# A change to a kernel

A Trainium2 kernel in raw Bass. Each change is traced through the code before it is run; then its result is given, and at the end why.

## The inputs

From the reference program:

~~~python
kernel_name = 'mk_audio_tower_d1_tok_audfeat1024_r4_b6c59b'
~~~

The reference program's inputs, by name, type and shape:

~~~text
x: float32 [8, 750, 256]
L0_attn_bind_key: float32 [256]
L0_attn_unbind_key: float32 [256]
L0_attn_gate: float32 [1]
L0_attn_decay: float32 []
L0_ffn_integration_weight: float32 [256]
L0_ffn_mu: float32 [256]
L0_ffn_router_w1: float32 [256, 64]
L0_ffn_router_b1: float32 [64]
L0_ffn_router_w2: float32 [64, 8]
L0_ffn_router_b2: float32 [8]
L0_ffn_halt_w1: float32 [256, 64]
L0_ffn_halt_b1: float32 [64]
L0_ffn_halt_w2: float32 [64, 1]
L0_ffn_halt_b2: float32 [1]
L0_ffn_expert_w1: float32 [8, 512, 64]
L0_ffn_expert_b1: float32 [8, 64]
L0_ffn_expert_w2: float32 [8, 64, 768]
L0_ffn_expert_b2: float32 [8, 768]
L0_ffn_shared_w1: float32 [512, 64]
L0_ffn_shared_b1: float32 [64]
L0_ffn_shared_w2: float32 [64, 768]
L0_ffn_shared_b2: float32 [768]
L0_ffn_shared_weight: float32 []
L0_ffn_refine_w1: float32 [256, 512]
L0_ffn_refine_b1: float32 [512]
L0_ffn_refine_w2: float32 [512, 256]
L0_ffn_refine_b2: float32 [256]
~~~

## The kernel

This version passes the check below. Parts that the changes do not touch are left out, as marked.

~~~python
import concourse.bass as bass
from concourse import mybir
from contextlib import ExitStack
P = 128
BATCH, SEQ, D = 8, 750, 256
SEG, DIL = 256, 2
NS = -(-SEQ // SEG)
NT = BATCH * NS
TAIL = (SEQ - (NS - 1) * SEG + DIL - 1) // DIL
E, HID, REF = 8, 64, 512
KD = D // P
EC = E * HID // P
PC = EC - 1
ORDER = [1, 2, 3, 4, 5, 6, 0, 7]
REP, NREP = 36, 4
MR = (NREP - 1) * REP + E
BR = 3
LN_EPS = 1e-5
_KEPT = [[("ident", P), ("part", 6), ("decay", 1), ("gate", 1), ("sw", 1), ("b1r", 1),
          ("w2r", E), ("b2r", E), ("mu", D), ("iw", D), ("rb2", D), ("w2h", 1), ("b1e", EC), ("b1s", 1),
          ("rb1", REF // P), ("hb2", 1), ("w1r", KD * HID)],
         [("w1s", 2 * KD * P), ("w1e", 2 * KD * E * HID)],
         [("r1", KD * REF)]]
_STAGED = [[("bind", KD * D), ("unbind", KD * D)],
           [("expand", EC * P), ("w2a", 3 * 3 * D), ("w2b", 3 * 3 * D)],
           [("r2", REF // P * D), ("w2e", PC * 3 * D)]]
_ALL = sum(_KEPT + _STAGED, [])
def _columns(groups):
    return sum(n for group in groups for _, n in group)
def _offsets():
    at, out = 0, {}
    for name, n in _ALL:
        out[name] = (at, n)
        at += n
    return out
OFF = _offsets()
NKEPT, NSTAGED = _columns(_KEPT), _columns(_STAGED)
TAN, RB = BR * BR * D, BR * D
NWORK = NS * (TAN + RB) + 2 * BR * D + 2 * BR * D + 2 * D
class Tile:
    def __init__(self, b, s, low=None):
        self.b, self.s = b, s
        self.n = b * NS + s
        self.low = self.n if low is None else low
    def at(self, k):
        q, s = divmod(self.s + k, NS)
        return Tile(self.b + q, s, self.low + k)
    def exists(self):
        return not isinstance(self.n, int) or 0 <= self.n < NT
def passed(eng, sem, tile, back=0, per=1, step=None):
    step = per if step is None else step
    if tile.low - back < 0:
        assert isinstance(tile.n, int)
        return
    eng.wait_ge(sem, (tile.n - back) * per + step)
PARTS = [slice(0, 2), slice(2, EC)]
ENDS = [slice(0, HID), slice(HID, P)]
def audio_layer(nc, x, params, out):
    fp32, f32r, bf16 = mybir.dt.float32, mybir.dt.float32r, mybir.dt.bfloat16
    u32 = mybir.dt.uint32
    ALU, ACT, AX = mybir.AluOpType, mybir.ActivationFunctionType, mybir.AxisListType
    ctx = ExitStack()
    with ctx:
        def sb(name, shape, dt=fp32):
            return ctx.enter_context(nc.sbuf_tensor(name, shape, dt))
        def ps(name, cols):
            return ctx.enter_context(nc.psum_tensor(name, [P, cols], fp32))
        def sem(name):
            return ctx.enter_context(nc.semaphore(name))
        par = sb("par", [P, NKEPT])
        work = sb("work", [P, NWORK])
        def pv(name, rows=P):
            a, n = OFF[name]
            return par[0:rows, a:a + n]
        def staged(name, rows=P):
            a, n = OFF[name]
            return work[0:rows, a - NKEPT:a - NKEPT + n]
        ident = pv("ident")
# ... lines 79 to 85 left out
        r2 = [sb(f"r2_{w}", [P, REF // P, D], f32r) for w in ("hi", "lo")]
        SK = HID + 2
# ... lines 88 to 102 left out
        w0 = NS * TAN
        rb = [work[:, w0 + s * RB:w0 + (s + 1) * RB].rearrange("p (j d) -> p j d", j=BR)
              for s in range(NS)]
        w0 += NS * RB
        pq = work[:, w0:w0 + 2 * BR * D].rearrange("p (j a d) -> p j a d", j=BR, a=2)
        w0 += 2 * BR * D
        gw = work[:, w0:w0 + BR * D].rearrange("p (j d) -> p j d", j=BR)
        w0 += BR * D
        sp2 = work[:, w0:w0 + BR * D].rearrange("p (j d) -> p j d", j=BR)
        w0 += BR * D
        acc = work[:, w0:w0 + 2 * D].rearrange("p (a d) -> p a d", a=2)
        assert w0 + 2 * D == NWORK
        spare = work[:, NSTAGED:NSTAGED + 3 * 3 * D]
        assert NSTAGED + 3 * 3 * D <= NWORK
        xa = [sb(f"xa{s}", [P, D]) for s in range(NS)]
        xT = sb("xT", [P, KD, P])
        sc = sb("sc", [P, P])
        smx = sb("smx", [P, NS])
        nmx = sb("nmx", [P, NS])
        ex = sb("ex", [P, P])
        esum = sb("esum", [P, NS])
        rinv = sb("rinv", [P, 1])
        eT = sb("eT", [P, P])
        h = sb("h", [P, D])
        st = sb("st", [P, 6])
# ... lines 128 to 173 left out
        x2T = sb("x2T", [P, KD, P])
        rg = sb("rg", [P, REF // P, P])
        rgp = [sb(f"rg_{w}", [P, REF // P, P], f32r) for w in ("hi", "lo")]
        yt = sb("yt", [P, D])
        y = [sb(f"y{s}", [P, D]) for s in range(NS)]
        ctl = [ps("ctl0", 1024), ps("ctl1", 1024)]
        refined = ctl[0][:, 3 * D:4 * D]
        pa = ps("pa", 512)
        pb = ps("pb", 512)
        cd = ps("cd", 1024)
        pc, pd = cd[:, 0:512], cd[:, 512:1024]
        par_in = [sem(f"par_in{i}") for i in range(len(_KEPT))]
        stage_in = [sem(f"stage_in{i}") for i in range(len(_STAGED))]
        x_in = [sem(f"x_in{s}") for s in range(NS)]
        y_out = [sem(f"y_out{s}") for s in range(NS)]
        pad_zero, set_dve, set_act, set_pe, set_pool = (
            sem(n) for n in ("pad_zero", "set_dve", "set_act", "set_pe", "set_pool"))
        dve_link = sem("dve_link")
        (xT_ps, score_ps, eT_ps, att_ps, xnT_ps, retr_ps, xfT_ps, rh_ps, lg_ps, mT_ps, me_ps, s1_ps, e1_ps,
         halt1_ps, u1_ps, x1T_ps, s2_ps, e2_ps, halt2_ps, u2_ps, x2T_ps, rl1_ps, rl2_ps) = (
            sem(n) for n in ("xT_ps score_ps eT_ps att_ps xnT_ps retr_ps xfT_ps rh_ps lg_ps mT_ps me_ps s1_ps "
                             "e1_ps halt1_ps u1_ps x1T_ps s2_ps e2_ps halt2_ps u2_ps x2T_ps rl1_ps rl2_ps").split())
        (xT_sb, ex_sb, eT_sb, xfT_sb, rh_sb, tw_sb, mT_sb, me_sb, s1_sb, e1_sb, th1_sb, u1_sb, x1T_sb, s2_sb,
         e2_sb, th2_sb, u2_sb, x2T_sb, rg_sb, sp1_sb, sp2_sb, gh1_sb, gh2_sb,
         rgh_sb, eb1_sb, eb2_sb) = (
            sem(n) for n in ("xT_sb ex_sb eT_sb xfT_sb rh_sb tw_sb mT_sb me_sb s1_sb e1_sb th1_sb u1_sb x1T_sb "
                             "s2_sb e2_sb th2_sb u2_sb x2T_sb rg_sb sp1_sb sp2_sb gh1_sb gh2_sb rgh_sb eb1_sb eb2_sb").split())
        (smax_v, mv1_v, xn_v, scan_v, mv2_v, xf_v, dif_v, mask_v, hm1_v, x1_v, hm2_v,
         x2_v, y_v, gl1_v, gl2_v, pq1_v, sl1_v, sl2_v, en1_v, en2_v) = (
            sem(n) for n in ("smax_v mv1_v xn_v scan_v mv2_v xf_v dif_v mask_v hm1_v x1_v hm2_v "
                             "x2_v y_v gl1_v gl2_v pq1_v sl1_v sl2_v en1_v en2_v").split())
        vpe1_g, rs1_g, hx_g, vpe2_g, rs2_g, u0_g, bs_g, base_g, hl1_g, hl2_g, u1_g, rgl_g = (
            sem(n) for n in "vpe1_g rs1_g hx_g vpe2_g rs2_g u0_g bs_g base_g hl1_g hl2_g u1_g rgl_g".split())
        block = ctx.enter_context(nc.Block())
        def pairs(tile, j, c):
            return mexp[tile.s][:, :, :].rearrange("p (c j) m -> p j c m", j=2)[:, j, c, :]
        def run(slot):
            for t in range(-2, NT + 3):
                slot(Tile(t // NS, t % NS))
        @block.sync
        def _(sp):
            def load(groups, i, dst, first, done):
                a = _columns(groups[0:i])
                z = a + _columns(groups[i:i + 1])
                sp.dma_start(dst[:, a:z], params[:, first + a:first + z]).then_inc(done[i], 16)
            x_pairs = x.rearrange("(r two) d -> r (two d)", two=DIL)
            load(_STAGED, 0, work, NKEPT, stage_in)
            load(_KEPT, 0, par, 0, par_in)
            for s in range(2):
                sp.dma_start(xa[s][:, :], x_pairs[s * P:(s + 1) * P, 0:D]).then_inc(x_in[s], 16)
            load(_STAGED, 1, work, NKEPT, stage_in)
            load(_STAGED, 2, work, NKEPT, stage_in)
            load(_KEPT, 1, par, 0, par_in)
            load(_KEPT, 2, par, 0, par_in)
            sp.wait_ge(pad_zero, 1)
            def slot(t):
                z, o = t.at(3), t.at(-3)
                if z.exists() and z.low > 1:
                    rows = TAIL if z.s == NS - 1 else P
                    passed(sp, att_ps, z, back=NS)
                    src = x_pairs[bass.ds(z.b * (SEQ // DIL) + z.s * P, rows), 0:D]
                    sp.dma_start(xa[z.s][0:rows, :], src).then_inc(x_in[z.s], 16)
                if o.exists():
                    passed(sp, y_v, o)
                    sp.dma_start(out[bass.ds(o.n * P, P), :], y[o.s][:, :]).then_inc(y_out[o.s], 16)
            run(slot)
            for s in range(NS):
                sp.wait_ge(y_out[s], 16 * BATCH)
        @block.gpsimd
        def _(pool):
            TT = nc.gpsimd.tensor_tensor
# ... lines 245 to 250 left out
            def mask_lo(tile, j, done, gl_v, read, back):
                passed(pool, gl_v, tile)
                passed(pool, me_sb, tile, per=2, step=j + 1)
                passed(pool, read, tile, back=back, per=BR, step=j + 2)
                for c in [slice(0, 2), slice(2, PC)] if j == 0 else [slice(0, PC)]:
                    TT(hm[1][:, j, c, :], gl[:, c, :], pairs(tile, j, c), ALU.mult).then_inc(done, 1)
            def slot(t):
                f, n, m, o = t.at(1), t.at(-1), t.at(-2), t.at(-3)
                if t.exists():
                    for j in range(2):
                        mask_lo(t, j, hl1_g, gl1_v, *((u2_ps, 2) if m.exists() else (u1_ps, 1)))
                if o.exists():
                    passed(pool, rgh_sb, o)
                    passed(pool, rl2_ps, o, back=1)
                    TT(rgp[1][:, :, :], rg[:, :, :], rgp[0][:, :, :].bitcast(fp32), ALU.subtract).then_inc(rgl_g, 1)
                if f.exists():
                    passed(pool, mv1_v, f)
                    TT(vpe1[:, :], mv1[:, 1:2], eps_t[:, :], ALU.add).then_inc(vpe1_g, 1)
                    passed(pool, vpe1_g, f)
                    TT(rs1[:, :], vpe1[:, :], mhalf_t[:, :], ALU.pow).then_inc(rs1_g, 1)
                    passed(pool, xn_v, f)
                    passed(pool, mv2_v, f, back=1)
                    TT(hx[:, :], h[:, :], xn[:, :], ALU.add).then_inc(hx_g, 1)
                if m.exists():
                    passed(pool, x1_v, m)
                    passed(pool, x2_v, m, back=1)
                    TT(u1[:, :], x1[m.s][:, :], pv("mu"), ALU.subtract).then_inc(u1_g, 1)
                if t.exists():
                    passed(pool, y_v, t, back=NS)
                    TT(base[t.s][:, :], h2[:, :], xf[t.s][:, :], ALU.add).then_inc(bs_g, 1)
                    passed(pool, bs_g, t)
                    TT(base[t.s][:, :], base[t.s][:, :], ib[:, :], ALU.add).then_inc(base_g, 1)
                if n.exists():
                    after = (u1_ps, -1) if t.exists() else (u2_ps, 1)
                    mask_lo(n, 0, hl2_g, gl2_v, *after)
                if f.exists():
                    passed(pool, mv2_v, f)
                    TT(vpe2[:, :], mv2[:, 1:2], eps_t[:, :], ALU.add).then_inc(vpe2_g, 1)
                    passed(pool, vpe2_g, f)
                    TT(rs2[:, :], vpe2[:, :], mhalf_t[:, :], ALU.pow).then_inc(rs2_g, 1)
                if n.exists():
                    mask_lo(n, 1, hl2_g, gl2_v, *after)
                if f.exists():
                    passed(pool, xf_v, f)
                    passed(pool, x1_v, f, back=NS)
                    TT(u0[f.s][:, :], xf[f.s][:, :], pv("mu"), ALU.subtract).then_inc(u0_g, 1)
                    if f.low == 0:
                        pool.wait_ge(stage_in[2], 16)
                        pool.wait_ge(set_act, 3)
                        for name, w in (("r2", r2), ("w2e", w2e)):
                            flat = [p[:, :, :].rearrange("p c m -> p (c m)") for p in w]
                            last = TT(flat[1], staged(name), flat[0].bitcast(fp32), ALU.subtract)
                        last.then_inc(set_pool, 1)
            run(slot)
        @block.tensor
        def _(pe):
# ... lines 307 to 313 left out
            pe.wait_ge(par_in[0], 16)
            def hidden(dst, rows, w, chunks, rhs, nk, done=None):
                for c in chunks:
                    for q in range(nk):
                        last = mm(dst[0:rows, c * P:(c + 1) * P], w[:, q, c, :], rhs[:, q, :],
                                  start=(q == 0), stop=(q == nk - 1))
                if done is not None:
                    last.then_inc(done, 1)
            def shared_control(dst, sa, sb, done, ncols):
                for a in range(0, ncols, 512):
                    z = min(ncols, a + 512)
                    mm(dst[:, a:z], sa[:, :], w2sa[:, a:z], start=True, stop=False)
                    last = mm(dst[:, a:z], sb[:, :], w2sb[:, a:z], start=False, stop=True)
                last.then_inc(done, 1)
            def spans(ncols):
                return [(a, min(ncols, a + 512)) for a in range(0, ncols, 512)]
            def expert_hi(dst, j, tile, hi_v, a, z):
                for c in range(PC):
                    if j == 0 and a == 0 and c == 2:
                        passed(pe, hi_v, tile, per=3, step=2)
                    for i in range(2):
                        mm(dst[:, a:z], hm[0][:, j, c, :], w2e[i][:, c, a:z], start=(c == 0 and i == 0), stop=False)
            def expert_end(dst, j, tile, end_v, ncols):
                passed(pe, end_v, tile, per=2, step=j + 1)
                for a, z in spans(ncols):
                    mm(dst[:, a:z], hm[0][:, j, PC, :], w2a[:, 1 + j, a:z], start=False, stop=False)
            def expert_lo(dst, j, tile, lo_g, end_sb, done, ncols):
                rows = MR if j == 0 else P
                passed(pe, lo_g, tile, per=3, step=2 * j + 1)
                for a, z in spans(ncols):
                    for c in range(PC):
                        if j == 0 and a == 0 and c == 2:
                            passed(pe, lo_g, tile, per=3, step=2)
                        mm(dst[:, a:z], hm[1][:, j, c, :], w2e[0][:, c, a:z], start=False, stop=False)
                passed(pe, end_sb, tile, per=2, step=j + 1)
                for a, z in spans(ncols):
                    last = mm(dst[:, a:z], end[tile.s][0:rows, j, :], w2b[0:rows, 1 + j, a:z], start=False, stop=True)
                last.then_inc(done, 1)
            def expert_control(dst, j, tile, hi_v, end_v, lo_g, end_sb, done, ncols):
                for a, z in spans(ncols):
                    expert_hi(dst, j, tile, hi_v, a, z)
                expert_end(dst, j, tile, end_v, ncols)
                expert_lo(dst, j, tile, lo_g, end_sb, done, ncols)
            def slot(t):
                z, f, n, m, o = t.at(2), t.at(1), t.at(-1), t.at(-2), t.at(-3)
                if t.exists():
                    passed(pe, s1_sb, t)
                    mm(pb[:, 0:1], sh1[:, :], pv("w2h"), start=True, stop=True).then_inc(halt1_ps, 1)
                    passed(pe, mT_sb, t)
                    both = maskT[:, :, :].rearrange("e j m -> e (j m)")
                    for c in range(EC):
                        last = mm(cd[:, 2 * c * P:2 * (c + 1) * P], expandb[:, c, :], both, start=True, stop=True)
                        if c % 2:
                            last.then_inc(me_ps, 1)
# ... lines 368 to 371 left out
                    if m.exists():
                        passed(pe, u2_sb, m, per=BR, step=2)
                    else:
                        passed(pe, u1_sb, t, back=1, per=BR)
                    shared_control(ctl[0], sa1, sb1, u1_ps, 2 * D)
                if o.exists():
                    hidden(ctl[1][:, 512:1024], P, r1, range(EC // 2, EC), x2T, KD, rl1_ps)
                if f.exists():
                    passed(pe, ex_sb, f)
                    if t.exists():
                        passed(pe, me_sb, t, per=2, step=1)
                    else:
                        passed(pe, xT_sb, f)
                    nc.tensor.transpose(pc[:, 0:P], ex[:, :], ident).then_inc(eT_ps, 1)
                if t.exists():
                    if t.low == 0:
                        pe.wait_ge(set_pool, 3)
                    passed(pe, hm1_v, t, per=3, step=1)
                    if m.exists():
                        passed(pe, u2_sb, m, per=BR)
                    else:
                        passed(pe, u1_sb, t, back=1, per=BR, step=2)
                    expert_control(ctl[1], 0, t, hm1_v, en1_v, hl1_g, eb1_sb, u1_ps, 2 * D)
                if f.exists():
                    passed(pe, eT_sb, f)
                    if t.exists():
                        passed(pe, me_sb, t, per=2)
                    else:
                        passed(pe, smax_v, f)
                    mm(pd[:, 0:D], eT[:, :], xa[f.s][:, :], start=True, stop=True).then_inc(att_ps, 1)
                if t.exists():
                    passed(pe, hm1_v, t, per=3)
                    passed(pe, u1_sb, t, per=BR, step=1)
                    expert_control(ctl[0], 1, t, hm1_v, en1_v, hl1_g, eb1_sb, u1_ps, 2 * D)
                if o.exists():
                    passed(pe, rgl_g, o)
                    passed(pe, y_v, o, back=1)
                    for i, (part, w) in enumerate(((0, 0), (0, 1), (1, 0))):
                        for c in range(REF // P):
                            last = mm(refined, rgp[part][:, c, :], r2[w][:, c, :], start=(i == 0 and c == 0),
                                      stop=(i == 2 and c == REF // P - 1))
                    last.then_inc(rl2_ps, 1)
                if n.exists():
                    passed(pe, x1_v, n)
                    if f.exists():
                        passed(pe, eT_sb, f)
                    elif t.exists():
                        passed(pe, me_sb, t, per=2)
                    else:
                        passed(pe, x2T_sb, n, back=2)
                    for q in range(2 * KD):
                        src = (x1 if q < KD else v1)[n.s][:, (q % KD) * P:(q % KD + 1) * P]
                        last = nc.tensor.transpose(pc[:, q * P:(q + 1) * P], src, ident)
                    last.then_inc(x1T_ps, 1)
                if z.exists():
                    pe.wait_ge(x_in[z.s], 16 * (z.b + 1))
                    if n.exists():
                        passed(pe, x1T_sb, n)
                    elif f.exists():
                        passed(pe, eT_sb, f)
                    for q in range(KD):
                        last = nc.tensor.transpose(pc[:, q * P:(q + 1) * P], xa[z.s][:, q * P:(q + 1) * P], ident)
                    last.then_inc(xT_ps, 1)
                if n.exists():
                    passed(pe, x1T_sb, n)
                    if t.exists():
                        passed(pe, th1_sb, t)
                    else:
                        passed(pe, th2_sb, n, back=1)
                    hidden(pb, P, w1s, range(1), x1T, 2 * KD, s2_ps)
                if z.exists():
                    passed(pe, xT_sb, z)
                    if f.exists():
                        passed(pe, mv1_v, f)
                    for q in range(KD):
                        last = mm(pd[:, 0:P], xT[:, q, :], xT[:, q, :], start=(q == 0), stop=(q == KD - 1))
                    last.then_inc(score_ps, 1)
                if f.exists():
                    passed(pe, xn_v, f)
                    if z.exists():
                        passed(pe, xT_sb, z)
                    elif n.exists():
                        passed(pe, x1T_sb, n)
                    for q in range(KD):
                        last = nc.tensor.transpose(pc[:, q * P:(q + 1) * P], xn[:, q * P:(q + 1) * P], ident)
                    last.then_inc(xnT_ps, 1)
                if n.exists():
                    if t.exists():
                        passed(pe, e1_sb, t, per=2)
                    else:
                        passed(pe, e2_sb, n, back=1, per=2)
                    hidden(pa, P, w1e, range(EC), x1T, 2 * KD, e2_ps)
                if n.exists():
                    passed(pe, sl2_v, n)
                    if t.exists():
                        passed(pe, u1_sb, t, per=BR, step=2)
                    else:
                        passed(pe, u2_sb, n, back=1, per=BR)
                    passed(pe, rg_sb, n, back=2)
                    shared_control(ctl[1], sa2, sb2, u2_ps, 3 * D)
                    mm(pb[:, 0:1], sh2[:, :], pv("w2h"), start=True, stop=True).then_inc(halt2_ps, 1)
                if f.exists():
                    if f.low == 0:
# ... lines 475 to 504 left out
                if f.exists():
# ... lines 506 to 520 left out
                    passed(pe, rh_sb, f)
                    mm(pd[:, 0:E], rh[:, :], pv("w2r", HID), start=True, stop=True).then_inc(lg_ps, 1)
                if n.exists():
                    expert_lo(ctl[1], 1, n, hl2_g, eb2_sb, u2_ps, 3 * D)
# ... lines 525 to 556 left out
        def _(act):
            AF = nc.scalar.activation
            act.wait_ge(par_in[0], 16)
            AF(dcol, pv("decay"), ACT.Exp, scale=-1.0)
            AF(swc, pv("sw"), ACT.Exp, scale=-1.0).then_inc(set_act, 1)
            def constants():
                AF(identb[:, :], ident, ACT.Copy)
                act.wait_ge(stage_in[1], 16)
                AF(expandb[:, :, :].rearrange("p c m -> p (c m)"), staged("expand", E), ACT.Copy)
                AF(w2b[:, :, :].rearrange("p c m -> p (c m)"), staged("w2b"), ACT.Copy)
                AF(w2a[:, :, :].rearrange("p c m -> p (c m)"), staged("w2a"), ACT.Copy).then_inc(set_act, 1)
            def state(dst, cols, tile, ps_sem, done, read):
                passed(act, ps_sem, tile)
                passed(act, read, tile, back=1)
                AF(dst[:, :, :].rearrange("p k m -> p (k m)"), pc[:, 0:cols], ACT.Copy).then_inc(done, 1)
            def shared_units(tile, s_ps, s_sb, sh, sa, sb, halt_ps, sl_v):
                passed(act, s_ps, tile)
                passed(act, halt_ps, tile, back=1)
                passed(act, sl_v, tile, back=1)
                AF(sh[:, :], pb[:, 0:P], ACT.Gelu, bias=pv("b1s"))
                AF(sa[0:HID, :], pb[0:HID, 0:P], ACT.Gelu, bias=pv("b1s", HID))
                AF(sb[0:HID, :], pb[0:HID, 0:P], ACT.Gelu, bias=pv("b1s", HID)).then_inc(s_sb, 1)
            def expert_units(tile, e_ps, e_sb):
                passed(act, e_ps, tile)
                for c in range(EC):
                    a = OFF["b1e"][0] + c
                    last = AF(ge[:, c, :], pa[:, c * P:(c + 1) * P], ACT.Gelu, bias=par[:, a:a + 1])
                    if c % (EC // 2) == EC // 2 - 1:
                        last.then_inc(e_sb, 1)
            def hi_part(tile, e_sb, gh_sb):
                passed(act, e_sb, tile, per=2)
                AF(gh[:, :, :], ge[:, :, :], ACT.Copy).then_inc(gh_sb, 1)
            def end_hi(tile, j, hi_v, done):
                passed(act, hi_v, tile, per=3, step=2 + j)
                r = ENDS[j]
                AF(end[tile.s][r, j, :], hm[0][r, j, PC, :].bitcast(fp32), ACT.Copy).then_inc(done, 1)
            def unit(tile, j, done, ps_sem, ctl_t, kinds):
                passed(act, ps_sem, tile, per=BR, step=j + 1)
                AF(tan[tile.s][:, 1:kinds, j, :],
                   ctl_t[:, D:kinds * D].rearrange("p (a d) -> p a d", a=kinds - 1), ACT.Tanh, scale=0.5)
                AF(rb[tile.s][:, j, :], ctl_t[:, 0:D], ACT.Copy).then_inc(done, 1)
            def slot(t):
                z, f, n, m, o = t.at(2), t.at(1), t.at(-1), t.at(-2), t.at(-3)
                if t.exists():
                    passed(act, en2_v, t, back=NS, per=2)
                    passed(act, hl2_g, t, back=NS, per=3)
                    for i, (lo, hi) in enumerate(((0, 4), (4, 8))):
                        passed(act, me_ps, t, per=2, step=i + 1)
                        AF(mexp[t.s][:, lo:hi, :].rearrange("p c m -> p (c m)"), cd[:, lo * P:hi * P],
                           ACT.Copy).then_inc(me_sb, 1)
                        if i == 0:
                            hi_part(t, e1_sb, gh1_sb)
                    passed(act, dif_v, t)
                    AF(tw[:, :], dif[:, :], ACT.Tanh, scale=0.5).then_inc(tw_sb, 1)
# ... lines 611 to 613 left out
                    passed(act, x2_v, t, back=NS)
                    unit(t, 0, u1_sb, u1_ps, ctl[0], 2)
                    end_hi(t, 0, hm1_v, eb1_sb)
                if f.exists():
                    passed(act, eT_ps, f)
                    passed(act, att_ps, f, back=1)
                    AF(eT[:, :], pc[:, 0:P], ACT.Copy).then_inc(eT_sb, 1)
                    if f.low == 0:
                        constants()
                if t.exists():
                    passed(act, halt1_ps, t)
                    AF(th1[:, t.s:t.s + 1], pb[:, 0:1], ACT.Tanh, scale=0.5, bias=hb2h).then_inc(th1_sb, 1)
                    end_hi(t, 1, hm1_v, eb1_sb)
                if o.exists():
                    passed(act, rl1_ps, o)
                    passed(act, rgl_g, o, back=1)
                    for c in range(REF // P):
                        a = OFF["rb1"][0] + c
                        last = AF(rg[:, c, :], ctl[1][:, 512 + c * P:512 + (c + 1) * P], ACT.Gelu,
                                  bias=par[:, a:a + 1])
                    last.then_inc(rg_sb, 1)
                    passed(act, rg_sb, o)
                    passed(act, rl2_ps, o, back=1)
                    AF(rgp[0][:, :, :], rg[:, :, :], ACT.Copy).then_inc(rgh_sb, 1)
                if t.exists():
                    unit(t, 1, u1_sb, u1_ps, ctl[1], 2)
                if t.exists():
                    unit(t, 2, u1_sb, u1_ps, ctl[0], 2)
                if n.exists():
                    state(x1T, 2 * D, n, x1T_ps, x1T_sb, e2_ps)
                if z.exists():
                    passed(act, xT_ps, z)
                    AF(xT[:, :, :].rearrange("p k m -> p (k m)"), pc[:, 0:D], ACT.Copy).then_inc(xT_sb, 1)
                if n.exists():
                    shared_units(n, s2_ps, s2_sb, sh2, sa2, sb2, halt2_ps, sl2_v)
                    if t.exists():
                        passed(act, hm1_v, t, per=3)
                        passed(act, gl1_v, t)
                    else:
                        passed(act, hm2_v, n, back=1, per=3)
                        passed(act, gl2_v, n, back=1)
                    expert_units(n, e2_ps, e2_sb)
                    hi_part(n, e2_sb, gh2_sb)
                    passed(act, pq1_v, n)
                    unit(n, 0, u2_sb, u2_ps, ctl[1], 3)
                    for j in range(2):
                        end_hi(n, j, hm2_v, eb2_sb)
                nc.scalar.preload_act_table_set("softplus")
                if m.exists():
                    passed(act, u2_sb, m, per=BR)
                    AF(rb[m.s][:, :, :], rb[m.s][:, :, :], ACT.Softplus).then_inc(sp2_sb, 1)
                if t.exists():
                    passed(act, u1_sb, t, per=BR)
                    passed(act, x1_v, t, back=1)
                    AF(pq[:, :, 0, :], rb[t.s][:, :, :], ACT.Softplus).then_inc(sp1_sb, 1)
                nc.scalar.preload_act_table_set("exp_and_others")
                if z.exists():
                    passed(act, smax_v, z)
                    passed(act, eT_ps, z, back=1)
                    AF(ex[:, :], sc[:, :], ACT.Exp, bias=nmx[:, z.s:z.s + 1],
                       accum_out=esum[:, z.s:z.s + 1]).then_inc(ex_sb, 1)
                nc.scalar.preload_act_table_set("gelu_and_others")
                if f.exists() and f.low == 0:
                    act.wait_ge(stage_in[2], 16)
                    AF(r2[0][:, :, :].rearrange("p c m -> p (c m)"), staged("r2"), ACT.Copy)
                    AF(w2e[0][:, :, :].rearrange("p c m -> p (c m)"), staged("w2e"), ACT.Copy).then_inc(set_act, 1)
                if n.exists():
                    passed(act, halt2_ps, n)
                    AF(th2[:, n.s:n.s + 1], pb[:, 0:1], ACT.Tanh, scale=0.5, bias=hb2h).then_inc(th2_sb, 1)
                    unit(n, 1, u2_sb, u2_ps, ctl[0], 3)
                if f.exists():
                    state(xfT, D, f, xfT_ps, xfT_sb, e1_ps)
                if f.exists():
                    passed(act, rh_ps, f)
                    AF(rh[:, :], pd[0:HID, 0:P], ACT.Gelu, bias=pv("b1r", HID)).then_inc(rh_sb, 1)
                if f.exists():
                    shared_units(f, s1_ps, s1_sb, sh1, sa1, sb1, halt1_ps, sl1_v)
                if m.exists():
                    state(x2T, D, m, x2T_ps, x2T_sb, rl1_ps)
                if n.exists():
                    unit(n, 2, u2_sb, u2_ps, ctl[1], 3)
                if f.exists():
                    passed(act, mT_ps, f)
                    passed(act, u2_ps, f, back=NS, per=BR)
                    AF(end[f.s][0:MR, :, :], pc[0:MR, 0:2 * P].rearrange("p (j m) -> p j m", j=2), ACT.Copy)
                    AF(maskT[:, :, :].rearrange("p j m -> p (j m)"), pc[0:E, 0:2 * P], ACT.Copy).then_inc(mT_sb, 1)
                    if n.exists():
                        passed(act, hm2_v, n, per=3)
                        passed(act, gl2_v, n)
                    else:
                        passed(act, hm1_v, f, back=1, per=3)
                        passed(act, gl1_v, f, back=1)
                    expert_units(f, e1_ps, e1_sb)
            run(slot)
        @block.vector
        def _(dve):
            V = nc.vector
            links = [0]
            def link(ins):
                links[0] += 1
                ins.then_inc(dve_link, 1)
                dve.wait_ge(dve_link, links[0])
            V.memset(xa[NS - 1][96:P, :], 0.0).then_inc(pad_zero, 1)
            V.memset(half, 0.5)
            V.memset(mask[:, :, :], 0.0)
            V.memset(decays[:, :], 1.0)
            V.memset(ones[:, :], 1.0)
            for s in range(NS):
                link(V.memset(w3[s][:, :], 0.0))
            dve.wait_ge(par_in[0], 16)
            dve.wait_ge(set_act, 1)
            link(V.tensor_scalar(dcol, dcol, 1.0, None, ALU.add))
# ... lines 726 to 739 left out
            def split_shared():
                dve.wait_ge(set_act, 2)
                low = spare.rearrange("p (k m) -> p k m", k=3)
                link(V.tensor_tensor(spare, staged("w2b"), w2b[:, :, :].rearrange("p k m -> p (k m)").bitcast(fp32),
                                     ALU.subtract))
                for k in range(3):
                    last = V.tensor_scalar(low[:, k, :], low[:, k, :], part[3 + k], None, ALU.mult)
                link(last)
                for k in range(3):
                    last = V.scalar_tensor_tensor(w2b[:, k, :], w2b[:, k, :].bitcast(fp32), part[k], low[:, k, :],
                                                  ALU.mult, ALU.add)
                last.then_inc(set_dve, 1)
            def shared_lo(tile, s_sb, sh, sa, done):
                passed(dve, s_sb, tile)
                V.tensor_tensor(sa[HID:P, :], sh[0:HID, :], sa[0:HID, :].bitcast(fp32), ALU.subtract).then_inc(done, 1)
            def mask_hi(tile, j, e_sb, done, read, back):
                passed(dve, read, tile, back=back, per=BR, step=j + 2)
                for i, c in enumerate(PARTS if j == 0 else [slice(0, EC)]):
                    passed(dve, me_sb, tile, per=2, step=i + j + 1)
                    passed(dve, e_sb, tile, per=2, step=i + j + 1)
                    V.tensor_tensor(hm[0][:, j, c, :], ge[:, c, :], pairs(tile, j, c), ALU.mult).then_inc(done, 1)
            def end_lo(tile, j, gl_v, hi_v, done):
                passed(dve, gl_v, tile)
                passed(dve, hi_v, tile, per=3, step=2 + j)
                r = ENDS[j]
                V.tensor_tensor(hm[0][ENDS[1 - j], j, PC, :], gl[r, PC, :], mexp[tile.s][r, 2 * PC + j, :],
                                ALU.mult).then_inc(done, 1)
            def part_lo(tile, gh_sb, gl_v, read, back):
                passed(dve, gh_sb, tile)
                passed(dve, read, tile, back=back, per=3)
                V.tensor_tensor(gl[:, :, :], ge[:, :, :], gh[:, :, :].bitcast(fp32), ALU.subtract).then_inc(gl_v, 1)
            def output(o):
                passed(dve, rl2_ps, o)
                link(V.tensor_tensor(yt[:, :], refined, pv("iw"), ALU.mult))
                passed(dve, base_g, o)
                if o.b > 0:
                    dve.wait_ge(y_out[o.s], 16 * o.b)
                V.tensor_tensor(y[o.s][:, :], yt[:, :], base[o.s][:, :], ALU.add).then_inc(y_v, 1)
            def slot(t):
                z, f, n, m, o = t.at(2), t.at(1), t.at(-1), t.at(-2), t.at(-3)
                if t.exists():
                    last_ps, last_g, back = (u2_ps, hl2_g, 2) if m.exists() else (u1_ps, hl1_g, 1)
                    mask_hi(t, 0, e1_sb, hm1_v, last_ps, back)
                    part_lo(t, gh1_sb, gl1_v, last_g, back)
                    end_lo(t, 0, gl1_v, hm1_v, en1_v)
                    mask_hi(t, 1, e1_sb, hm1_v, last_ps, back)
                    end_lo(t, 1, gl1_v, hm1_v, en1_v)
                if n.exists():
                    passed(dve, pq1_v, n)
                    link(V.tensor_scalar(acc[:, :, :], pq[:, 0, :, :], w3[n.s][:, 0:1], None, ALU.mult))
                    for j in range(1, BR):
                        link(V.scalar_tensor_tensor(acc[:, :, :], pq[:, j, :, :], w3[n.s][:, j:j + 1], acc[:, :, :],
                                                    ALU.mult, ALU.add))
                    passed(dve, th1_sb, n)
                    link(V.tensor_scalar(nh[:, :], th1[:, n.s:n.s + 1], -0.5, -0.5, ALU.mult, ALU.add))
                    passed(dve, u0_g, n)
# ... lines 796 to 798 left out
                    V.scalar_tensor_tensor(x1[n.s][:, :], t2[:, :], 0.05, xf[n.s][:, :], ALU.mult,
                                           ALU.add).then_inc(x1_v, 1)
                if t.exists():
                    passed(dve, tw_sb, t)
# ... lines 803 to 805 left out
                if f.exists():
                    passed(dve, ex_sb, f)
                    link(V.reciprocal(rinv[:, :], esum[:, f.s:f.s + 1]))
                    passed(dve, att_ps, f)
                    passed(dve, hx_g, f, back=1)
# ... lines 811 to 828 left out
                if z.exists():
# ... lines 830 to 833 left out
                    V.tensor_scalar(nmx[:, z.s:z.s + 1], smx[:, z.s:z.s + 1], -1.0, None,
                                    ALU.mult).then_inc(smax_v, 1)
                if n.exists():
                    shared_lo(n, s2_sb, sh2, sa2, sl2_v)
# ... lines 838 to 894 left out
                if f.exists():
# ... lines 896 to 916 left out
                    V.scalar_tensor_tensor(side[:, :], lg[:, :], -2.0, side[:, :], ALU.mult, ALU.mult,
                                           accum_out=dif[:, :]).then_inc(dif_v, 1)
                    shared_lo(f, s1_sb, sh1, sa1, sl1_v)
                if t.exists():
# ... lines 921 to 924 left out
def _pack(i):
# ... lines 926 to 935 left out
    turn = (-(np.arange(D)[:, None] + np.arange(D)[None, :])) % D
# ... lines 937 to 958 left out
    twice = lambda w: np.tile(w, (P // HID, 1))
# ... lines 960 to 976 left out
def kernel(**inputs):
# ... lines 978 to 984 left out
    args = [nc.dram_tensor(n, a.shape, _mybir.dt.from_np(a.dtype), kind="ExternalInput").ap()
            for n, a in arrays.items()]
    out = nc.dram_tensor("out_dram", (NT * P, D), _mybir.dt.float32, kind="ExternalOutput").ap()
# ... lines 988 to 991 left out
~~~

## The check

Each version is built for the chip and then run in the instruction-level simulator with its race detector on. The run must end, and the outputs must be finite and agree with the reference within bounds. A version can fail by a data race, a semaphore race, a deadlock, NaN or inf, wrong values, a read of memory that it has not written, or a refusal by the build. The simulator fills memory that was never written with NaN and refuses most reads of bytes that still belong to an earlier tile.

## Change 1, to the kernel above

~~~diff
--- before.py
+++ after.py
@@ -15,6 +15,7 @@
 REP, NREP = 36, 4
 MR = (NREP - 1) * REP + E
 BR = 3
+NX = 2 * NS
 LN_EPS = 1e-5
 _KEPT = [[("ident", P), ("part", 6), ("decay", 1), ("gate", 1), ("sw", 1), ("b1r", 1),
           ("w2r", E), ("b2r", E), ("mu", D), ("iw", D), ("rb2", D), ("w2h", 1), ("b1e", EC), ("b1s", 1),
@@ -42,6 +43,7 @@
         self.b, self.s = b, s
         self.n = b * NS + s
         self.low = self.n if low is None else low
+        self.x, self.turn = self.n % NX, self.n // NX
     def at(self, k):
         q, s = divmod(self.s + k, NS)
         return Tile(self.b + q, s, self.low + k)
@@ -114,7 +116,7 @@
         assert w0 + 2 * D == NWORK
         spare = work[:, NSTAGED:NSTAGED + 3 * 3 * D]
         assert NSTAGED + 3 * 3 * D <= NWORK
-        xa = [sb(f"xa{s}", [P, D]) for s in range(NS)]
+        xa = [sb(f"xa{s}", [P, D]) for s in range(NX)]
         xT = sb("xT", [P, KD, P])
         sc = sb("sc", [P, P])
         smx = sb("smx", [P, NS])
@@ -184,7 +186,7 @@
         pc, pd = cd[:, 0:512], cd[:, 512:1024]
         par_in = [sem(f"par_in{i}") for i in range(len(_KEPT))]
         stage_in = [sem(f"stage_in{i}") for i in range(len(_STAGED))]
-        x_in = [sem(f"x_in{s}") for s in range(NS)]
+        x_in = [sem(f"x_in{s}") for s in range(NX)]
         y_out = [sem(f"y_out{s}") for s in range(NS)]
         pad_zero, set_dve, set_act, set_pe, set_pool = (
             sem(n) for n in ("pad_zero", "set_dve", "set_act", "set_pe", "set_pool"))
@@ -208,7 +210,7 @@
         def pairs(tile, j, c):
             return mexp[tile.s][:, :, :].rearrange("p (c j) m -> p j c m", j=2)[:, j, c, :]
         def run(slot):
-            for t in range(-2, NT + 3):
+            for t in range(-3, NT + 3):
                 slot(Tile(t // NS, t % NS))
         @block.sync
         def _(sp):
@@ -227,12 +229,12 @@
             load(_KEPT, 2, par, 0, par_in)
             sp.wait_ge(pad_zero, 1)
             def slot(t):
-                z, o = t.at(3), t.at(-3)
+                z, o = t.at(4), t.at(-3)
                 if z.exists() and z.low > 1:
                     rows = TAIL if z.s == NS - 1 else P
-                    passed(sp, att_ps, z, back=NS)
+                    passed(sp, att_ps, z, back=NX)
                     src = x_pairs[bass.ds(z.b * (SEQ // DIL) + z.s * P, rows), 0:D]
-                    sp.dma_start(xa[z.s][0:rows, :], src).then_inc(x_in[z.s], 16)
+                    sp.dma_start(xa[z.x][0:rows, :], src).then_inc(x_in[z.x], 16)
                 if o.exists():
                     passed(sp, y_v, o)
                     sp.dma_start(out[bass.ds(o.n * P, P), :], y[o.s][:, :]).then_inc(y_out[o.s], 16)
@@ -355,7 +357,7 @@
                 expert_end(dst, j, tile, end_v, ncols)
                 expert_lo(dst, j, tile, lo_g, end_sb, done, ncols)
             def slot(t):
-                z, f, n, m, o = t.at(2), t.at(1), t.at(-1), t.at(-2), t.at(-3)
+                z, f, n, m, o = t.at(3), t.at(1), t.at(-1), t.at(-2), t.at(-3)
                 if t.exists():
                     passed(pe, s1_sb, t)
                     mm(pb[:, 0:1], sh1[:, :], pv("w2h"), start=True, stop=True).then_inc(halt1_ps, 1)
@@ -391,26 +393,28 @@
                         passed(pe, u2_sb, m, per=BR)
                     else:
                         passed(pe, u1_sb, t, back=1, per=BR, step=2)
-                    expert_control(ctl[1], 0, t, hm1_v, en1_v, hl1_g, eb1_sb, u1_ps, 2 * D)
+                    expert_hi(ctl[1], 0, t, hm1_v, 0, 2 * D)
                 if f.exists():
                     passed(pe, eT_sb, f)
                     if t.exists():
                         passed(pe, me_sb, t, per=2)
                     else:
-                        passed(pe, smax_v, f)
-                    mm(pd[:, 0:D], eT[:, :], xa[f.s][:, :], start=True, stop=True).then_inc(att_ps, 1)
+                        passed(pe, smax_v, f.at(1))
+                    mm(pd[:, 0:D], eT[:, :], xa[f.x][:, :], start=True, stop=True).then_inc(att_ps, 1)
                 if t.exists():
                     passed(pe, hm1_v, t, per=3)
                     passed(pe, u1_sb, t, per=BR, step=1)
-                    expert_control(ctl[0], 1, t, hm1_v, en1_v, hl1_g, eb1_sb, u1_ps, 2 * D)
+                    expert_hi(ctl[0], 1, t, hm1_v, 0, 2 * D)
+                    expert_end(ctl[1], 0, t, en1_v, 2 * D)
+                    expert_lo(ctl[1], 0, t, hl1_g, eb1_sb, u1_ps, 2 * D)
+                    expert_end(ctl[0], 1, t, en1_v, 2 * D)
+                    expert_lo(ctl[0], 1, t, hl1_g, eb1_sb, u1_ps, 2 * D)
                 if o.exists():
-                    passed(pe, rgl_g, o)
+                    passed(pe, rgh_sb, o)
                     passed(pe, y_v, o, back=1)
-                    for i, (part, w) in enumerate(((0, 0), (0, 1), (1, 0))):
+                    for w in range(2):
                         for c in range(REF // P):
-                            last = mm(refined, rgp[part][:, c, :], r2[w][:, c, :], start=(i == 0 and c == 0),
-                                      stop=(i == 2 and c == REF // P - 1))
-                    last.then_inc(rl2_ps, 1)
+                            mm(refined, rgp[0][:, c, :], r2[w][:, c, :], start=(w == 0 and c == 0), stop=False)
                 if n.exists():
                     passed(pe, x1_v, n)
                     if f.exists():
@@ -423,14 +427,19 @@
                         src = (x1 if q < KD else v1)[n.s][:, (q % KD) * P:(q % KD + 1) * P]
                         last = nc.tensor.transpose(pc[:, q * P:(q + 1) * P], src, ident)
                     last.then_inc(x1T_ps, 1)
+                if o.exists():
+                    passed(pe, rgl_g, o)
+                    for c in range(REF // P):
+                        last = mm(refined, rgp[1][:, c, :], r2[0][:, c, :], start=False, stop=(c == REF // P - 1))
+                    last.then_inc(rl2_ps, 1)
                 if z.exists():
-                    pe.wait_ge(x_in[z.s], 16 * (z.b + 1))
+                    pe.wait_ge(x_in[z.x], 16 * (z.turn + 1))
                     if n.exists():
                         passed(pe, x1T_sb, n)
                     elif f.exists():
                         passed(pe, eT_sb, f)
                     for q in range(KD):
-                        last = nc.tensor.transpose(pc[:, q * P:(q + 1) * P], xa[z.s][:, q * P:(q + 1) * P], ident)
+                        last = nc.tensor.transpose(pc[:, q * P:(q + 1) * P], xa[z.x][:, q * P:(q + 1) * P], ident)
                     last.then_inc(xT_ps, 1)
                 if n.exists():
                     passed(pe, x1T_sb, n)
@@ -443,6 +452,8 @@
                     passed(pe, xT_sb, z)
                     if f.exists():
                         passed(pe, mv1_v, f)
+                    else:
+                        passed(pe, smax_v, z, back=1)
                     for q in range(KD):
                         last = mm(pd[:, 0:P], xT[:, q, :], xT[:, q, :], start=(q == 0), stop=(q == KD - 1))
                     last.then_inc(score_ps, 1)
@@ -596,7 +607,7 @@
                    ctl_t[:, D:kinds * D].rearrange("p (a d) -> p a d", a=kinds - 1), ACT.Tanh, scale=0.5)
                 AF(rb[tile.s][:, j, :], ctl_t[:, 0:D], ACT.Copy).then_inc(done, 1)
             def slot(t):
-                z, f, n, m, o = t.at(2), t.at(1), t.at(-1), t.at(-2), t.at(-3)
+                z, e, f, n, m, o = t.at(3), t.at(2), t.at(1), t.at(-1), t.at(-2), t.at(-3)
                 if t.exists():
                     passed(act, en2_v, t, back=NS, per=2)
                     passed(act, hl2_g, t, back=NS, per=3)
@@ -637,6 +648,13 @@
                     AF(rgp[0][:, :, :], rg[:, :, :], ACT.Copy).then_inc(rgh_sb, 1)
                 if t.exists():
                     unit(t, 1, u1_sb, u1_ps, ctl[1], 2)
+                nc.scalar.preload_act_table_set("exp_and_others")
+                if e.exists():
+                    passed(act, smax_v, e)
+                    passed(act, eT_ps, e, back=1)
+                    AF(ex[:, :], sc[:, :], ACT.Exp, bias=nmx[:, e.s:e.s + 1],
+                       accum_out=esum[:, e.s:e.s + 1]).then_inc(ex_sb, 1)
+                nc.scalar.preload_act_table_set("gelu_and_others")
                 if t.exists():
                     unit(t, 2, u1_sb, u1_ps, ctl[0], 2)
                 if n.exists():
@@ -646,6 +664,16 @@
                     AF(xT[:, :, :].rearrange("p k m -> p (k m)"), pc[:, 0:D], ACT.Copy).then_inc(xT_sb, 1)
                 if n.exists():
                     shared_units(n, s2_ps, s2_sb, sh2, sa2, sb2, halt2_ps, sl2_v)
+                nc.scalar.preload_act_table_set("softplus")
+                if m.exists():
+                    passed(act, u2_sb, m, per=BR)
+                    AF(rb[m.s][:, :, :], rb[m.s][:, :, :], ACT.Softplus).then_inc(sp2_sb, 1)
+                if t.exists():
+                    passed(act, u1_sb, t, per=BR)
+                    passed(act, x1_v, t, back=1)
+                    AF(pq[:, :, 0, :], rb[t.s][:, :, :], ACT.Softplus).then_inc(sp1_sb, 1)
+                nc.scalar.preload_act_table_set("gelu_and_others")
+                if n.exists():
                     if t.exists():
                         passed(act, hm1_v, t, per=3)
                         passed(act, gl1_v, t)
@@ -658,21 +686,6 @@
                     unit(n, 0, u2_sb, u2_ps, ctl[1], 3)
                     for j in range(2):
                         end_hi(n, j, hm2_v, eb2_sb)
-                nc.scalar.preload_act_table_set("softplus")
-                if m.exists():
-                    passed(act, u2_sb, m, per=BR)
-                    AF(rb[m.s][:, :, :], rb[m.s][:, :, :], ACT.Softplus).then_inc(sp2_sb, 1)
-                if t.exists():
-                    passed(act, u1_sb, t, per=BR)
-                    passed(act, x1_v, t, back=1)
-                    AF(pq[:, :, 0, :], rb[t.s][:, :, :], ACT.Softplus).then_inc(sp1_sb, 1)
-                nc.scalar.preload_act_table_set("exp_and_others")
-                if z.exists():
-                    passed(act, smax_v, z)
-                    passed(act, eT_ps, z, back=1)
-                    AF(ex[:, :], sc[:, :], ACT.Exp, bias=nmx[:, z.s:z.s + 1],
-                       accum_out=esum[:, z.s:z.s + 1]).then_inc(ex_sb, 1)
-                nc.scalar.preload_act_table_set("gelu_and_others")
                 if f.exists() and f.low == 0:
                     act.wait_ge(stage_in[2], 16)
                     AF(r2[0][:, :, :].rearrange("p c m -> p (c m)"), staged("r2"), ACT.Copy)
@@ -713,7 +726,9 @@
                 links[0] += 1
                 ins.then_inc(dve_link, 1)
                 dve.wait_ge(dve_link, links[0])
-            V.memset(xa[NS - 1][96:P, :], 0.0).then_inc(pad_zero, 1)
+            for s in (NS - 1, 2 * NS - 1):
+                last = V.memset(xa[s][96:P, :], 0.0)
+            last.then_inc(pad_zero, 1)
             V.memset(half, 0.5)
             V.memset(mask[:, :, :], 0.0)
             V.memset(decays[:, :], 1.0)
@@ -776,14 +791,14 @@
                     dve.wait_ge(y_out[o.s], 16 * o.b)
                 V.tensor_tensor(y[o.s][:, :], yt[:, :], base[o.s][:, :], ALU.add).then_inc(y_v, 1)
             def slot(t):
-                z, f, n, m, o = t.at(2), t.at(1), t.at(-1), t.at(-2), t.at(-3)
+                z, f, n, m, o = t.at(3), t.at(1), t.at(-1), t.at(-2), t.at(-3)
                 if t.exists():
                     last_ps, last_g, back = (u2_ps, hl2_g, 2) if m.exists() else (u1_ps, hl1_g, 1)
                     mask_hi(t, 0, e1_sb, hm1_v, last_ps, back)
+                    mask_hi(t, 1, e1_sb, hm1_v, last_ps, back)
                     part_lo(t, gh1_sb, gl1_v, last_g, back)
-                    end_lo(t, 0, gl1_v, hm1_v, en1_v)
-                    mask_hi(t, 1, e1_sb, hm1_v, last_ps, back)
-                    end_lo(t, 1, gl1_v, hm1_v, en1_v)
+                    for j in range(2):
+                        end_lo(t, j, gl1_v, hm1_v, en1_v)
                 if n.exists():
                     passed(dve, pq1_v, n)
                     link(V.tensor_scalar(acc[:, :, :], pq[:, 0, :, :], w3[n.s][:, 0:1], None, ALU.mult))
~~~

### Trace

1. Hunks in order.
 - `NX = 6`; `Tile` gains `x = n % 6` and `turn = n // 6`.
 - `xa` goes from 3 to 6 buffers (+3 KiB per partition) and `x_in` from 3 to 6 semaphores.
 - `run` starts at -3.
 - Sync loads tile t+4 into `xa[z.x]`, waiting on `att_ps` back=6.
 - PE: z = t+3; the expert groups are split so both `expert_hi` come first; the wait before attention is `f.at(1)`; `refined` is split around the x1T transposes; score gets an else-wait.
 - ACT: z = t+3, e = t+2; Exp moves ahead of `unit(t, 2)`; softplus moves ahead of `expert_units(n)`.
 - DVE: memset of `xa[2]` and `xa[5]`; z = t+3; both `mask_hi` before `part_lo` and the two `end_lo`.

2. x loads. Tiles 0 and 1 are preloaded into `xa[0]`, `xa[1]`. Sync slot -3 gives z=1, skipped by `z.low > 1`; slot -2 loads tile 2, slot 1 loads tile 5. Slot 2 gives z=6, x=0, and waits `att_ps >= 1`, tile 0's attention. The last load, tile 23 (x=5, turn=3), waits `att_ps >= 18`, tile 17. PE waits `x_in[5] >= 64` for tile 23: four loads (5, 11, 17, 23) of 16. The second load on a semaphore follows an attention that PE issued after its wait on the first, so no two loads on one semaphore are in flight. Counts agree.

3. Padding. TAIL = (750-512+1)//2 = 119. Tiles with s=2 have n%6 equal to 2 or 5. Rows 119..127 of both are zeroed by the memsets, which start at partition 96. The increment sits on the second; VectorE is strict FIFO, and sync waits `pad_zero` before loading tile 2 or 5. No unwritten row is read.

4. Is `xa` read elsewhere under `z.s` or `f.s`? The three printed PE reads are all renamed. Unprinted DVE lines cannot be checked. Sync frees the buffer by `att_ps` alone, which fits PE being the only reader.

5. Start of the pipeline, bank pd. Slot -3 scores tile 0 into pd; slot -2 scores tile 1, with f=-1 absent, and the new `passed(pe, smax_v, z, back=1)` waits for tile 0's read. Slot -1 does attention of tile 0 into pd, last written by score 1; `passed(pe, smax_v, f.at(1))` waits for tile 1. Both close.

6. Bank pc at slot -1: the ex transpose has `passed(pe, xT_sb, f)`, tile 0, but the last pc write was tile 1 in slot -2. Is ACT still reading? PE's own score in slot -2 waited `xT_sb` for z=1 first, so that read is over. In slot -2, tile 1's transposes follow score 0's wait on `xT_sb` 0. Safe.

7. `sc` is one buffer. DVE writes tile t+3's scores in slot t while ACT's Exp for e=t+2 also runs in slot t. The printed DVE wait `passed(dve, ex_sb, f)` covers only t+1. Is the overwrite ordered? Lines 830 to 833 are left out. The scores come from PE's matmul, which waits `xT_sb` of z; ACT makes that copy after Exp(e) in the same slot, and ScalarE is strict FIFO. So pd's data for t+3 exists only after Exp(t+2) finished. That orders a write of `sc` taken from pd.

8. `ex`: Exp(e) waits `eT_ps` back=1, tile t+1's transpose. `nmx` and `esum` use column s: z.s differs from e.s; column reuse is three tiles apart, for `esum` behind `smax_v` and the DVE's in-order reads, for `nmx` behind the DVE's wait on `ex_sb`. `xT`: ACT's copy waits `xT_ps` of z, issued on PE after score z-1, and matmuls complete in order. No hazard there.

9. PE expert order. `expert_hi(ctl[1], 0)` opens bank 0 of ctl[1]; `expert_hi(ctl[0], 1)` opens bank 0 of ctl[0]; attention uses pd. These are three banks, so no `first_mm` clears another group's bits. Before ctl[0], `u1_sb` step 1 shows `unit(t, 0)` has read it. `a=0, z=512` is one bank. `u1_ps` still rises shared, j=0, j=1.

10. DVE masks. `mask_hi(t, 1)` needs `u2_ps` step 3 of tile t-2, from the previous slot, or `u1_ps` of the previous tile. `end_lo` writes `ENDS[1-j]` of chunk PC, while ACT's `end_hi` reads `ENDS[j]`: disjoint partitions. `expert_hi` reads only c < PC, and `expert_end` waits `en1_v`. `gl` is made before `end_lo` through `gl1_v`. `expert_units(n)` overwrites `ge` only after `hm1_v` = 3 and `gl1_v`.

11. Could PE and ACT deadlock? `expert_hi` j=1 needs `hm1_v` 3 and `u1_sb` 1. `expert_lo` 0 needs `hl1_g` and `eb1_sb` 1; `expert_lo` 1 needs `eb1_sb` 2. ACT issues `end_hi(t, 1)` before `unit(t, 1)`, after eT and th1, whose PE producers are earlier in the slot. Exp then needs `smax_v(t+2)` from the previous DVE slot and `eT_ps(t+1)`, already met. No cycle.

12. `refined` is ctl[0] columns 768..1023, second bank. The first passes need `rgh_sb`; then only transposes into pc; then `rgl_g` and the closing pass. `rgp[0]` is rewritten after `rl2_ps`. The later `rl2_ps` now follows `x1_v(n)`; could DVE's `output(o)` block that? Between the masks and `x1_v` only lines 796 to 798 are unseen, inside the x1 arithmetic, and the printed text there has no call to `output`. Within the slot Pool's `rgl_g` needs rgh, the previous `rl2_ps` and, ahead of it on the queue, `mask_lo` of t, for which PE has already waited in `expert_lo`.

13. Softplus moved. sp2 waits `u2_sb` of m, complete from the previous slot. sp1 waits all three `u1_sb` of t and `x1_v` of n, the printed reader of `pq`. `unit(n, 0)` still waits `pq1_v`. Each function has its table preload before it and gelu's after. Whether unseen DVE lines read `pq` for another stage is not shown.

14. Tail: z vanishes at slot 21 and e at slot 22. f with z absent already occurred before, so its branches exist; Exp(23) runs in slot 21, attention 23 in slot 22.

15. Space: 3 KiB of growth, and the total cannot be formed. The named semaphores come to 102 against the 256 on the core, of which some are reserved. PSUM is unchanged.

16. No fault found. The riskiest access is DVE's `sc` overwrite beside ACT's Exp, closed by `passed(pe, xT_sb, z)` before the score together with Exp's place ahead of the xT copy. What remains is in unseen lines. The forecast is a pass.

Verdict before the run: it passes the check (chance of passing: 84 in 100).

### Result

The version passed the check. It also gave the right result on a Trainium2 chip.

## Why change 1 passed

A near version failed with a data race:

~~~text
PsumBankConflict: PSUM bank conflict (core 0): PE WRITE(cd) and the earlier DVE READ(cd) both use PSUM bank 7, partitions 0-31, and nothing orders them: the earlier instruction is DVE instruction #25 and engine PE is only synchronized with DVE instructions through #24.
[cut]
~~~

From that version to this one (the hunks that bear on the fault; 5 others are left out):

~~~diff
--- before.py
+++ after.py
@@ -400,18 +400,20 @@
                         passed(pe, me_sb, t, per=2)
                     else:
-                        passed(pe, smax_v, f)
+                        passed(pe, smax_v, f.at(1))
                     mm(pd[:, 0:D], eT[:, :], xa[f.x][:, :], start=True, stop=True).then_inc(att_ps, 1)
                 if t.exists():
                     passed(pe, hm1_v, t, per=3)
                     passed(pe, u1_sb, t, per=BR, step=1)
-                    expert_control(ctl[0], 1, t, hm1_v, en1_v, hl1_g, eb1_sb, u1_ps, 2 * D)
+                    expert_hi(ctl[0], 1, t, hm1_v, 0, 2 * D)
+                    expert_end(ctl[1], 0, t, en1_v, 2 * D)
+                    expert_lo(ctl[1], 0, t, hl1_g, eb1_sb, u1_ps, 2 * D)
+                    expert_end(ctl[0], 1, t, en1_v, 2 * D)
+                    expert_lo(ctl[0], 1, t, hl1_g, eb1_sb, u1_ps, 2 * D)
                 if o.exists():
-                    passed(pe, rgl_g, o)
+                    passed(pe, rgh_sb, o)
                     passed(pe, y_v, o, back=1)
-                    for i, (part, w) in enumerate(((0, 0), (0, 1), (1, 0))):
+                    for w in range(2):
                         for c in range(REF // P):
-                            last = mm(refined, rgp[part][:, c, :], r2[w][:, c, :], start=(i == 0 and c == 0),
-                                      stop=(i == 2 and c == REF // P - 1))
-                    last.then_inc(rl2_ps, 1)
+                            mm(refined, rgp[0][:, c, :], r2[w][:, c, :], start=(w == 0 and c == 0), stop=False)
                 if n.exists():
                     passed(pe, x1_v, n)
~~~

The easiest break is at start-up, in PSUM bank `pd`. With `z` moved to `t.at(3)`, slot -3 scores tile 0 and slot -2 scores tile 1 into `pd`. Slot -1 then writes tile 0's attention there, with no `t` whose `me_sb` wait could help. `passed(pe, smax_v, f.at(1))` requires `smax_v >= 2`, so DVE has finished with tile 1's scores.

The near version had `passed(pe, smax_v, f)`, a wait for 1. Its message says PE WRITE(cd) meets DVE READ(cd) #25 in bank 7, with PE synchronized only through #24. The PSUM tensors in order take 2+2+1+1+2 banks, so `pd`, the second half of `cd`, is bank 7. Likely #24 signals tile 0's `smax_v` and #25 reads tile 1's scores; the DVE line that reads the scores is left out. The kernel before the change was safe with `f`, because `z = t.at(2)` made tile 0 the last one scored before that attention.

The rule is in the message and in the Trainium skill's PSUM page: accesses by two engines to one bank and quadrant must be ordered. Between the two scores, the added `passed(pe, smax_v, z, back=1)` does the same job; a run without it is not shown.

The trace in hindsight. The forecast was right. Step 5 decided it: it found both start-up writes to `pd` and the two `smax_v` waits that order them, including the one the near version lacked. Step 16 instead named the `sc` overwrite as the riskiest access; its ordering argument stands.

Step 4 is false in its count: "The three printed PE reads are all renamed". There are two printed PE reads of `xa`: the attention matmul with `xa[f.x]` and the transpose with `xa[z.x]`. The other numbers recount correctly, among them waits of 18 and 64, TAIL 119 and 102 semaphores.

Steps 4, 7, 12 and 13 leaned partly on left-out lines: other `xa` readers, the `sc` write, the code before `x1_v`, other `pq` readers. The pass settles these for the checker, and the chip result was right in the run reported.

To carry over. When a pipeline stage is moved one tile earlier, recheck in the start-up slots every wait that guards a shared PSUM bank: unless an earlier wait of the same engine already covers it, the wait must name the last tile written there before the new write, not the tile being processed.
